# A change to a kernel

A Trainium2 kernel in raw Bass. Each change is traced through the code before it is run; then its result is given, and at the end why.

## The inputs

From the reference program:

~~~python
kernel_name = 'mk_gnn_resnorm_d4_gnn_r8_04a2d6'
~~~

The reference program's inputs, by name, type and shape:

~~~text
x: float32 [6250, 128]
src: int32 [206250]
dst: int32 [206250]
edge_attr_32: float32 [206250, 32]
edge_weight: float32 [206250]
L0_gnn_W1: float32 [128, 128]
L0_gnn_b1: float32 [128]
L0_gnn_W2: float32 [128, 128]
L0_gnn_b2: float32 [128]
L0_gnn_W3: float32 [128, 128]
L0_gnn_b3: float32 [128]
L1_gnn_Wq: float32 [128, 128]
L1_gnn_bq: float32 [128]
L1_gnn_Wk: float32 [128, 128]
L1_gnn_bk: float32 [128]
L1_gnn_Wv: float32 [128, 128]
L1_gnn_bv: float32 [128]
L1_gnn_We: float32 [32, 128]
L1_gnn_Wskip: float32 [128, 128]
L1_gnn_bskip: float32 [128]
L1_gnn_W1: float32 [128, 128]
L1_gnn_b1: float32 [128]
L1_gnn_W2: float32 [128, 128]
L1_gnn_b2: float32 [128]
L2_gnn_W_msg: float32 [128, 128]
L2_gnn_W_upd: float32 [128, 256]
L2_gnn_b_upd: float32 [128]
L3_gnn_W: float32 [128, 128]
L3_gnn_b: float32 [128]
~~~

## The kernel

This version passes the check below. Parts that the changes do not touch are left out, as marked.

~~~python
from contextlib import ExitStack
import concourse.bass as bass
from concourse import mybir
F32 = mybir.dt.float32
BF16 = mybir.dt.bfloat16
I32 = mybir.dt.int32
I16 = mybir.dt.int16
ALU = mybir.AluOpType
ACT = mybir.ActivationFunctionType
AX = mybir.AxisListType
P = 128
N_NODES = 6250
N_EDGES = 206250
WN = -(-N_NODES // P)
SLOTS = 16
HALF = SLOTS // 2
TILES = -(-(-(-N_EDGES // P)) // SLOTS) * SLOTS
ITERS = TILES // SLOTS
SUP = 4
GROUPS = TILES // SUP
# ... lines 21 to 26 stand in the diff
HC = 32
KV = 2 * P
YW = 2 * P + HEADS
GRP = 7
NG = WN // GRP
# ... lines 32 to 35 left out
LINEARS = ["conv1", "conv2", "conv3", "q", "qe", "k", "v", "attr_out", "skip", "mlp1", "mlp2",
           "msg", "upd_agg", "upd_h", "hyp"]
LIN = {n: i for i, n in enumerate(LINEARS)}
WEIGHTS = ["conv1", "conv2", "conv3", "q", "k", "v", "skip", "mlp1", "mlp2", "msg", "upd_agg", "upd_h", "hyp"]
BIASES = ["conv1", "conv2", "conv3", "q", "k", "v", "skip", "mlp1", "mlp2", "upd", "hyp"]
WI = {n: i for i, n in enumerate(WEIGHTS + ["qe", "attr_out"])}
# ... lines 42 to 45 left out
def build(nc, x_in, src_pt, dst_pt, dst_ext, wgt_pt, attr_pt, weights, we, we_t, biases, out):
    def dram(name, shape, dt):
        return nc.dram_tensor(name, shape, dt).ap()
    table = [dram(f"table{k}", (NPAD, P), F32) for k in range(5)]
    kv_table = dram("kv_table", (NPAD, KV), F32)
    v_edges = dram("v_edges", (P, TILES, P), F32)
    alpha_rows = dram("alpha_rows", (HEADS, EPAD), F32)
# ... lines 53 to 58 stand in the diff
        def sb(name, shape, dt):
            return ctx.enter_context(nc.sbuf_tensor(name, shape, dt))
        def sem(name):
            return ctx.enter_context(nc.semaphore(name))
        X = sb("X", [P, WN, P], F32)
        U0 = sb("U0", [P, TILES * HEADS], F32)
        U = U0[:, 0:WN * P].rearrange("p (w f) -> p w f", f=P)
        alpha = U0[:, :].rearrange("p (t h) -> p t h", h=HEADS)
        BIG = sb("BIG", [P, 19072], F32)
        B1 = BIG[:, 0:WN * P].rearrange("p (w f) -> p w f", f=P)
        B2 = BIG[:, WN * P:2 * WN * P].rearrange("p (w f) -> p w f", f=P)
# ... lines 70 to 83 stand in the diff
        sc_s = BIG[:, 0:HEADS * TILES].rearrange("p (h j) -> p h j", h=HEADS)
        sc_m = BIG[:, 6656:6656 + HEADS * TILES].rearrange("p (h j) -> p h j", h=HEADS)
        reset_f = BIG[:, 13120:13120 + TILES]
        reset_b = BIG[:, 13120 + TILES:13120 + 2 * TILES]
        d_cur = BIG[:, 13120 + 2 * TILES:13120 + 3 * TILES].bitcast(I32)
        sc_w = X
        iota_n = sb("iota_n", [P, NPAD], I16)
        src_i = sb("src_i", [P, TILES], I32)
        dst_f = sb("dst_f", [P, TILES], F32)
# ... lines 93 to 99 left out
        XT = work[:, GRP * P:2 * GRP * P].rearrange("p (g f) -> p g f", f=P)
        tmp7 = work[:, 2 * GRP * P:3 * GRP * P].rearrange("p (g f) -> p g f", f=P)
# ... lines 102 to 107 left out
        D = sb("D", [P, SUP, P], F32)
        a16 = sb("a16", [P, SUP * HEADS], F32)
        W = sb("W", [P, len(WI), P], F32)
        Bv = sb("Bv", [P, len(BI), P], F32)
        zeros = sb("zeros", [1, 512], F32)
        ones = sb("ones", [P, 1], F32)
        ident = sb("ident", [P, P], F32)
        thr = sb("thr", [P, 1], F32)
        thr_i = sb("thr_i", [P, 1], I32)
        negp = sb("negp", [P, WN], F32)
# ... lines 118 to 123 stand in the diff
        inorm = sb("inorm", [P, WN], F32)
        st = [sb(f"st{i}", [P, WN], F32) for i in range(6)]
        den = sb("den", [P, WN, HEADS], F32)
        fin8 = sb("fin8", [P, 16], F32)
        rowc = sb("rowc", [4, 4, 132], F32)
        cin = sb("cin", [P, 8], F32)
# ... lines 130 to 136 stand in the diff
        s_const = sem("s_const")
        s_dve = sem("s_dve")
        s_ask = sem("s_ask")
# ... lines 140 to 147 stand in the diff
        l_copied = sem("l_copied")
        l_product = sem("l_product")
        l_evac = sem("l_evac")
        l_split = sem("l_split")
        s_table = sem("s_table")
        s_slot = [sem(f"s_slot{j}") for j in range(SLOTS)]
        s_idx = sem("s_idx")
        PASSES = ["agg0", "agg1", "agg2", "agg3", "agg4"]
        p_tile = {k: sem("tile_ready_" + k) for k in PASSES + ["attA", "attC"]}
        p_hot = {k: [sem(f"hot_ready{j}_" + k) for j in range(SUP)] for k in PASSES + ["attC"]}
        p_used = {k: [sem(f"hot_used{j}_" + k) for j in range(SUP)] for k in PASSES + ["attC"]}
# ... lines 159 to 179 left out
        s_gate = sem("s_gate")
        block = ctx.enter_context(nc.Block())
        def tf_range(eng, w):
            t0 = eng.value_load(tf[0:1, bass.ds(w, 1)], min_val=0, max_val=GROUPS - 1)
            t1 = eng.value_load(tf[0:1, bass.ds(w + 1, 1)], min_val=0, max_val=GROUPS - 1)
# ... lines 185 to 188 left out
        def _(sp):
            n = [0]
            def load(dst, src):
                sp.dma_start(dst, src).then_inc(s_load, 16)
                n[0] += 16
# ... lines 194 to 200 stand in the diff
            for h in range(HEADS):
                r = slice(h * HC, (h + 1) * HC)
                sp.wait_ge(s_const, 1)
                load(W[r, WI["qe"], r], we_t[r, :])
# ... lines 205 to 208 left out
            sp.wait_ge(s_tf, 1)
            sp.dma_start(tf_dram, tf_ci[0:64, :]).then_inc(s_tables, 16)
            sp.wait_ge(s_tables, 16)
# ... lines 212 to 217 stand in the diff
                sp.dma_start(dst, U).then_inc(s_table, 16)
            def relay(k):
                base = gathered[0]
                with sp.Fori(0, ITERS) as i:
                    landed = sp.snap(i * 16 + (16 + base))
                    for j in range(SLOTS):
                        sp.wait_ge(s_slot[j], landed)
# ... lines 225 to 233 stand in the diff
            for h in range(2):
                sp.dma_start(primer[h], tf_ci[0:64, :]).then_inc(a_save[h], 16)
            base = gathered[0]
            gathered[0] += 16 * ITERS
            with sp.Fori(0, ITERS) as i:
                landed = sp.snap(i * 16 + (16 + base))
                loaded = sp.snap(i * 16 + 16)
                for h in range(2):
                    done = sp.value_load(group_done[0:1, bass.ds(i * RING + (h * 2 + 1), 1)],
                                         min_val=1, max_val=STEPS + 1)
                    sp.wait_ge(a_step, done)
                    sp.sem_inc(s_gate, 1)
# ... lines 246 to 256 left out
                    sp.sem_inc(p_tile["attA"], HALF // SUP)
# ... lines 258 to 277 left out
            for h in range(2):
                sp.wait_ge(a_save[h], (ITERS + 1) * 16)
            sp.dma_start(wgt, wgt_pt).then_inc(s_wgt, 16)
            with sp.Fori(0, ITERS) as i:
                loaded = sp.snap(i * 16 + 16)
                for h in range(2):
                    done = sp.value_load(group_done[0:1, bass.ds(i * RING + (h * 2 + 1), 1)],
                                         min_val=1, max_val=STEPS + 1)
                    sp.wait_ge(p_used["attC"][SUP - 1], done + 1)
                    sp.sem_inc(s_gate, 1)
                    hs = slice(h * HALF, (h + 1) * HALF)
                    sp.dma_start(ring2[:, hs, :], attr_pt[:, bass.ds(i * SLOTS + h * HALF, HALF), :]).then_inc(c_attr[h], 16)
                    sp.dma_start(G1[:, hs, :], v_edges[:, bass.ds(i * SLOTS + h * HALF, HALF), :]).then_inc(c_v[h], 16)
# ... lines 291 to 298 stand in the diff
            full = N_NODES // P
            rest = N_NODES - full * P
            sp.dma_start(out[0:full * P, :].rearrange("(w p) f -> p w f", p=P), X[:, 0:full, :]).then_inc(s_out, 16)
            sp.dma_start(out[full * P:N_NODES, :], X[0:rest, full, :]).then_inc(s_out, 16)
            sp.wait_ge(s_out, 32)
        @block.gpsimd
        def _(pool):
            g = nc.gpsimd
            g.memset(W[:, WI["qe"]:WI["attr_out"] + 1, :], 0.0).then_inc(s_const, 1)
            g.memset(zeros[:, :], 0.0).then_inc(s_const, 1)
            g.memset(ones[:, :], 1.0).then_inc(s_const, 1)
            g.memset(ident[:, :], 0.0).then_inc(s_const, 1)
            g.iota(iota_n[:, :], [[1, NPAD]], base=0, channel_multiplier=0).then_inc(s_const, 1)
            g.iota(thr_i[:, :], [[0, 1]], base=0, channel_multiplier=P).then_inc(s_const, 1)
# ... lines 313 to 319 stand in the diff
            pool.wait_ge(s_tf, 3)
            gathered = [0]
            def gathers(k, tab, width, writes):
                base = gathered[0]
                gathered[0] += 16 * ITERS
                pool.wait_ge(s_table, 16 * writes)
                ring = G1 if width == P else G2
                calls = base // 16 * 2
                with pool.Fori(0, ITERS) as i:
                    for h in range(2):
                        done = pool.value_load(group_done[0:1, bass.ds(i * RING + (h * 2 + 1), 1)],
                                               min_val=1, max_val=STEPS + 1)
                        pool.wait_ge(a_step if k == "attA" else p_used[k][SUP - 1], done)
                        pool.sem_inc(s_gate, 1)
                        if width == KV:
                            pool.wait_ge(a_save[h], i * 16 + 16)
                            pool.sem_inc(s_gate, 1)
                        g.tensor_copy(idx[:, h * HALF:(h + 1) * HALF],
                                      src_i[:, bass.ds(i * SLOTS + h * HALF, HALF)]).then_inc(s_idx, 1)
                        pool.wait_ge(s_idx, i * 2 + (h + 1 + calls))
                        pool.sem_inc(s_gate, 1)
                        for j in range(h * HALF, (h + 1) * HALF):
# ... lines 342 to 351 stand in the diff
                    s = te + w
                    pool.wait_ge(p_tile["attC"], te + 1)
                    pool.wait_ge(p_used["attC"][SUP - 1], s + 1)
                    pool.sem_inc(s_gate, 1)
                    eb = U0[:, bass.ds(te * (SUP * HEADS), SUP * HEADS)].rearrange("p (t h) -> p t h", h=HEADS)
                    at = ring2[:, :, :].rearrange("p a b -> p (a b)")[:, bass.ds((te % RING) * (SUP * HC), SUP * HC)]
                    yv = Y[:, bass.ds((s % 2) * (SUP * YW), SUP * YW)].rearrange("p (t f) -> p t f", f=YW)
                    for h in range(HEADS):
                        last = g.tensor_tensor(yv[:, :, P + h * HC:P + (h + 1) * HC],
# ... lines 361 to 379 stand in the diff
            def linear(name, wname=None):
                b = NG * lins[0]
                assert LIN[name] == lins[0]
                lins[0] += 1
                with pe.Fori(0, NG) as i:
                    pe.wait_ge(l_staged, i + (b + 1))
                    pe.wait_ge(l_copied, i + (b + 1))
                    for j in range(GRP):
                        last = t.transpose(psT[:, j * P:(j + 1) * P], stage[:, j, :], ident[:, :])
                    last.then_inc(l_transposed, 1)
                    pe.wait_ge(l_copied, i + (b + 2))
                    pe.wait_ge(l_evac, i + (b + 1))
                    for j in range(GRP):
                        last = t.matmul(psO[:, j * P:(j + 1) * P], XT[:, j, :], W[:, WI[wname or name], :],
                                        start=True, stop=True)
                    last.then_inc(l_product, 1)
            def windows(k, width, rhs, degree=False):
                with pe.Fori(0, WN) as w:
                    t0, t1 = tf_range(pe, w)
                    pe.wait_ge(p_bank[k], w + 1)
                    wide = width + 1 if degree else width
                    at = (w % 2) * 512
                    t.matmul(psA[:, bass.ds(at, wide)], zeros[0:1, 0:P], zeros[0:1, 0:wide], start=True, stop=False)
                    with pe.Fori(t0, t1 + 1) as tt:
                        s = tt + w
                        n_step = pe.snap(s + 1)
                        pe.wait_ge(p_tile[k], tt + 1)
                        if k == "attC":
                            pe.wait_ge(c_y, n_step)
                            pe.wait_ge(c_ya, n_step)
                        for j in range(SUP):
                            pe.wait_ge(p_hot[k][j], n_step)
                            if degree:
                                t.matmul(psA[:, bass.ds(at + width, 1)], D[:, j, :], ones[:, :], start=False, stop=False)
                            last = t.matmul(psA[:, bass.ds(at, width)], D[:, j, :], rhs(tt, s, j), start=False, stop=False)
                            last.then_inc(p_used[k][j], 1)
                    t.matmul(psA[:, bass.ds(at, wide)], zeros[0:1, 0:P], zeros[0:1, 0:wide], start=False, stop=True
# ... lines 417 to 426 stand in the diff
            linear("v")
            with pe.Fori(0, WN) as w:
                t0, t1 = tf_range(pe, w)
                qp = BIG[:, 0:WN * 384].bitcast(BF16)
                with pe.Fori(t0, t1 + 1) as tt:
# ... lines 432 to 434 left out
                    for j in range(SUP):
                        for k in range(3):
                            last = t.matmul(psA[:, bass.ds((s % 2) * 1024 + j * 256, 2 * P)],
# ... lines 438 to 449 left out
            for d in range(2):
# ... lines 451 to 454 left out
                t.transpose(psH[:, 2 * P:2 * P + 4], rowc[:, 2 + d, d:P + d], ident[0:4, 0:4]).then_inc(t_tr, 1)
            for b in range(TBLK):
# ... lines 457 to 461 left out
                for h in range(HEADS):
                    last = t.transpose(psT[:, (b % 2) * 512 + h * P:(b % 2) * 512 + h * P + nt],
                                       rows_t[0:nt, b, h, :], ident[0:nt, 0:nt])
                last.then_inc(t_tr, 1)
# ... lines 466 to 472 stand in the diff
            windows("agg4", P, ring_rhs)
        @block.scalar
        def _(act):
# ... lines 476 to 481 left out
            lins = [0]
            act.sem_inc(l_copied, 1)
            def linear():
                b = NG * lins[0]
                lins[0] += 1
                with act.Fori(0, NG) as i:
                    act.wait_ge(l_transposed, i + (b + 2))
                    act.wait_ge(l_product, i + (b + 1))
                    a.activation(XT[:, :, :], grp(psT), ACT.Copy).then_inc(l_copied, 1)
            def evacuate(k, width, dst, extra=None):
                act.sem_inc(p_bank[k], 2)
                with act.Fori(0, WN) as w:
                    act.wait_ge(p_win[k], w + 1)
                    if extra is not None:
# ... lines 496 to 509 stand in the diff
            with act.Fori(0, WN) as w:
                t0, t1 = tf_range(act, w)
                with act.Fori(t0, t1 + 1) as tt:
                    s = tt + w
                    act.wait_ge(p_tile["attA"], tt + 1)
                    act.wait_ge(a_qx, s + 1)
                    act.wait_ge(a_hot, s + 1)
                    a.activation(DTa[:, :], drow.rearrange("p a b -> p (a b)")[:, bass.ds((tt % RING) * (SUP * P), SUP * P)],
                                 ACT.Abs, bias=negp[:, bass.ds(w, 1)]).then_inc(a_abs, 1)
# ... lines 519 to 527 left out
            for b in range(TBLK):
                nt = min(P, TILES - b * P)
                act.wait_ge(t_tr, TBLK + 4 + b + 1)
                a.activation(alpha[:, b * P:b * P + nt, :].rearrange("p t h -> p h t"),
                             psT[:, (b % 2) * 512:(b % 2) * 512 + 512].rearrange("p (h c) -> p h c", h=HEADS)[:, :, 0:nt],
                             ACT.Copy).then_inc(t_cp, 1)
            evacuate("attC", YW, BIG)
            linear()
            linear()
            linear()
            on_ask(B1, B1, ACT.Tanh)
            linear()
# ... lines 540 to 546 stand in the diff
            on_ask(st[0][:, :], st[0][:, :], ACT.Sqrt)
            on_ask(st[2][:, :], st[2][:, :], ACT.Ln)
            linear()
            evacuate("agg4", P, U0)
# ... lines 551 to 554 left out
        def _(dve):
            v = nc.vector
            n = [0]
            def c(ins):
                n[0] += 1
                ins.then_inc(s_dve, 1)
                dve.wait_ge(s_dve, n[0])
            asks = [0]
            def ask(ins):
                asks[0] += 1
                ins.then_inc(s_ask, 1)
                if asks[0] < ASKS:
                    dve.wait_ge(s_reply, asks[0])
# ... lines 568 to 581 stand in the diff
            c(v.tensor_scalar(tmp_i[0:1, 0:GROUPS], tmp_i[0:1, 0:GROUPS], WN - 1, None, ALU.min))
            c(v.tensor_tensor(group_done[:, RING:], tmp_i[0:1, 0:GROUPS], iota_t, ALU.add))
# ... lines 584 to 601 stand in the diff
            dve.sem_inc(l_evac, 1)
            def linear(src, dst, bias=None, split=None):
                b = NG * lins[0]
                lins[0] += 1
                def put(i):
                    v.tensor_copy(stage[:, :, :], src[:, bass.ds(i * GRP, GRP), :]).then_inc(l_staged, 1)
                def take(i, k):
# ... lines 609 to 615 stand in the diff
                        else:
                            v.tensor_tensor(d, o, bb, ALU.add).then_inc(l_evac, 1)
                        return
                    if bias is None:
                        v.tensor_copy(tmp7[:, :, :], o).then_inc(l_split, 1)
                    else:
                        v.tensor_tensor(tmp7[:, :, :], o, bb, ALU.add).then_inc(l_split, 1)
                    base = split[1]
                    kk = base + k * 6 if isinstance(k, int) else k * 6 + base
                    dve.wait_ge(l_split, kk + 1)
                    if dst is not None and split[2]:
# ... lines 627 to 642 stand in the diff
                put(0)
                with dve.Fori(0, NG - 1) as i:
                    dve.wait_ge(l_transposed, i + (b + 2))
                    put(i + 1)
                    take(i, i)
                take(NG - 1, NG - 1)
                dve.wait_ge(l_evac, b + NG + 1)
            def seed(k):
                for j in range(SUP):
                    dve.sem_inc(p_used[k][j], 1)
            def one_hots(k, weighted=False):
                seed(k)
                with dve.Fori(0, WN) as w:
                    t0, t1 = tf_range(dve, w)
                    with dve.Fori(t0, t1 + 1) as tt:
                        s = tt + w
                        n_step = dve.snap(s + 1)
                        i0 = iota_n[:, bass.ds(w * P, P)]
                        for j in range(SUP):
                            dve.wait_ge(p_used[k][j], n_step)
                            at = bass.ds(tt * SUP + j, 1)
                            if weighted:
                                v.tensor_scalar(D[:, j, :], i0, dst_f[:, at], wgt[:, at],
                                                ALU.is_equal, ALU.mult).then_inc(p_hot[k][j], 1)
                            else:
                                v.tensor_scalar(D[:, j, :], i0, dst_f[:, at], None, ALU.is_equal).then_inc(p_hot[k][j], 1)
                dve.wait_ge(p_bank[k], WN + 2)
            def tt(o, x0, x1, op):
                c(v.tensor_tensor(o, x0, x1, op))
            def layernorm(y):
# ... lines 673 to 677 left out
                c(v.tensor_reduce(st[0][:, :], y, AX.X, ALU.add))
                ask(v.tensor_scalar(st[0][:, :], st[0][:, :], 1.0 / P, LN_EPS, ALU.mult, ALU.add))
                c(v.reciprocal(st[1][:, :], st[0][:, :]))
# ... lines 681 to 690 stand in the diff
                tt(U, U, bc(inorm[:, :], full), ALU.mult)
                tt(U, U, bias_full(f"conv{k + 1}"), ALU.add)
                if k < 2:
# ... lines 694 to 705 stand in the diff
            dve.sem_inc(a_hot, 1)
            dve.sem_inc(a_step, 1)
            with dve.Fori(0, WN) as w:
                t0, t1 = tf_range(dve, w)
                with dve.Fori(t0, t1 + 1) as te:
                    s = te + w
                    dve.wait_ge(p_tile["attA"], te + 1)
# ... lines 713 to 716 left out
                    at = ring2[:, :, :].rearrange("p a b -> p (a b)")[:, bass.ds((te % RING) * (SUP * HC), SUP * HC)]
# ... lines 718 to 794 left out
            for k in (1, 2):
# ... lines 796 to 798 left out
                c(v.tensor_scalar(B1, B1, 0.7978845608028654, None, ALU.mult))
                ask(v.tensor_tensor(B1, B1, B3, ALU.mult))
                c(v.tensor_scalar(B1, B1, 0.5, 0.5, ALU.mult, ALU.add))
# ... lines 802 to 809 stand in the diff
            c(v.tensor_scalar(U, U, 0.0, None, ALU.max))
            layernorm(U)
            tt(B1, X[:, :, :], X[:, :, :], ALU.mult)
# ... lines 813 to 856 left out
    extra = EPAD - N_EDGES
    dst = pad(a["dst"], extra, NO_NODE)
# ... lines 859 to 887 left out
~~~

## The check

Each version is built for the chip and then run in the instruction-level simulator with its race detector on. The run must end, and the outputs must be finite and agree with the reference within bounds. A version can fail by a data race, a semaphore race, a deadlock, NaN or inf, wrong values, a read of memory that it has not written, or a refusal by the build. The simulator fills memory that was never written with NaN and refuses most reads of bytes that still belong to an earlier tile.

## Change 1, to the kernel above

~~~diff
--- before.py
+++ after.py
@@ -21,6 +21,15 @@
 RING = SLOTS // SUP
 STEPS = GROUPS + WN - 1
 NPAD = WN * P
+BW = 16
+BN = NPAD // BW
+BCOL = BW * WN
+BHALF = BCOL // 2
+BSUP = 2
+BGROUPS = TILES // BSUP
+BSTEPS = BGROUPS + BN - 1
+BPB = P // BW
+HP = 3 * P + 2
 EPAD = TILES * P
 NO_NODE = 8191
 HEADS = 4
@@ -53,6 +62,8 @@
     ex_rows = dram("ex_rows", (HEADS, EPAD), F32)
     tf_dram = dram("tf_dram", (64, 1), I32)
     primer = dram("primer", (2, 64, 1), I32)
+    btf_dram = dram("btf_dram", (4 * P, 1), I32)
+    adj = dram("adj", (WN, P, NPAD), BF16)
     dst16 = dram("dst16", (1, EPAD), I16)
     ctx = ExitStack()
     with ctx:
@@ -70,14 +81,18 @@
         B3 = BIG[:, WN * YW:WN * YW + WN * P].rearrange("p (w f) -> p w f", f=P)
         qparts = BIG[:, 0:WN * 384].bitcast(BF16).rearrange("p (w k f) -> p w k f", k=3, f=2 * P)
         agg_y = BIG[:, 0:WN * YW].rearrange("p (w f) -> p w f", f=YW)
-        src_lo = BIG[:, 0:TILES]
-        src_hi = BIG[:, TILES:2 * TILES]
-        lo_hot = BIG[:, 4096:4096 + SLOTS * 64].bitcast(BF16).rearrange("p (s c) -> p s c", c=P)
-        hi_hot = BIG[:, 5120:5120 + SLOTS * 32].bitcast(BF16).rearrange("p (s c) -> p s c", c=64)
-        dq_i = BIG[:, 5888:5888 + TILES].bitcast(I32)
-        dlast_i = BIG[0:64, 8192:8192 + TILES].bitcast(I32)
-        dlast_f = BIG[0:64, 10240:10240 + TILES]
-        iota_t = BIG[0:1, 16384 + 1024:16384 + 1024 + GROUPS].bitcast(I32)
+        cols = BIG[:, 0:3 * TILES].rearrange("p (t k) -> p t k", k=3)
+        pair_hot = BIG[:, 4848:4848 + BSUP * BCOL // 2].bitcast(BF16).rearrange("p (j c) -> p j c", c=BCOL)
+        lo_hot = BIG[:, 5632:5632 + BSUP * 64].bitcast(BF16).rearrange("p (j c) -> p j c", c=P)
+        deg_hot = BIG[:, 5760:5760 + BSUP * 32].bitcast(BF16).rearrange("p (j c) -> p j c", c=64)
+        wtab = BIG[:, 5824:5824 + 2 * BN].rearrange("p (w k) -> p w k", k=2)
+        wtab_i = BIG[:, 6624:6624 + 2 * BN].bitcast(I32)
+        dq_i = BIG[:, 17424:17424 + TILES].bitcast(I32)
+        dlast_i = BIG[:, 8192:8192 + TILES].bitcast(I32)
+        dlast_f = BIG[:, 10240:10240 + TILES]
+        ADJ = BIG[:, 12800:12800 + NPAD].bitcast(BF16)
+        Hp = BIG[:, 0:WN * HP // 2].bitcast(BF16).rearrange("p (w f) -> p w f", f=HP)
+        iota_t = BIG[0:1, 7424:7424 + GROUPS].bitcast(I32)
         tmp_i = BIG[:, 12288:12288 + TILES].bitcast(I32)
         tmp_i2 = BIG[:, 14336:14336 + TILES].bitcast(I32)
         rows_t = BIG[:, 0:TBLK * 512].rearrange("p (b h c) -> p b h c", h=HEADS, c=P)
@@ -118,6 +133,13 @@
         negp_i = sb("negp_i", [P, WN], I32)
         tf_cnt = sb("tf_cnt", [P, 1], F32)
         tf_ci = sb("tf_ci", [P, 1], I32)
+        btf_cnt = sb("btf_cnt", [P, 8], F32)
+        btf_ci = sb("btf_ci", [P, 4], I32)
+        btf = sb("btf", [1, 4 * P], I32)
+        colt = sb("colt", [P, BSUP, 3], F32)
+        wof = sb("wof", [P, 2], F32)
+        pair_f32 = BIG[:, 4848:4848 + BGROUPS]
+        zeros_b = sb("zeros_b", [1, BHALF], BF16)
         tf = sb("tf", [1, 64], I32)
         group_done = sb("group_done", [1, RING + GROUPS], I32)
         onorm = sb("onorm", [P, WN], F32)
@@ -130,7 +152,7 @@
         psA = ctx.enter_context(nc.psum_tensor("psA", [P, 2048], F32))
         psT = ctx.enter_context(nc.psum_tensor("psT", [P, 1024], F32))
         psO = ctx.enter_context(nc.psum_tensor("psO", [P, 1024], F32))
-        psH = psA[:, 0:512]
+        psH = psO[:, 0:512]
         def grp(ps):
             return ps[:, 0:GRP * P].rearrange("p (g f) -> p g f", f=P)
         s_load = sem("s_load")
@@ -140,8 +162,18 @@
         s_reply = sem("s_reply")
         s_tf = sem("s_tf")
         s_tables = sem("s_tables")
-        s_hot = sem("s_hot")
-        s_hist = sem("s_hist")
+        b_hot = [sem(f"b_hot{j}") for j in range(BSUP)]
+        b_used = [sem(f"b_used{j}") for j in range(BSUP)]
+        b_win = sem("b_win")
+        b_bank = sem("b_bank")
+        b_block = sem("b_block")
+        b_stored = sem("b_stored")
+        b_deg = sem("b_deg")
+        b_wof = sem("b_wof")
+        b_colt = sem("b_colt")
+        d_block = [sem(f"d_block{j}") for j in range(2)]
+        d_read = [sem(f"d_read{j}") for j in range(2)]
+        d_sum = [sem(f"d_sum{j}") for j in range(2)]
         s_misc = sem("s_misc")
         l_staged = sem("l_staged")
         l_transposed = sem("l_transposed")
@@ -194,7 +226,7 @@
             load(src_i[:, :], src_pt)
             load(dst_f[:, :].bitcast(I32), dst_pt)
             load(dq_i, dst_ext[1:1 + EPAD].rearrange("(q j) -> q j", q=P))
-            load(dlast_i, dst_pt[P - 1:P, :].partition_broadcast(64).rearrange("a b c -> a (b c)"))
+            load(dlast_i, dst_pt[P - 1:P, :].partition_broadcast(P).rearrange("a b c -> a (b c)"))
             load(X[:, :, :], x_in.rearrange("(w p) f -> p w f", p=P))
             for k, wt in enumerate(weights):
                 load(W[:, k, :], wt)
@@ -212,6 +244,35 @@
             sp.dma_start(tf[0:1, :], tf_dram.rearrange("a b -> b a")).then_inc(s_tables, 16)
             sp.wait_ge(s_tf, 2)
             sp.dma_start(dst16.rearrange("a (q j) -> (a q) j", q=P), BIG[:, 16384:16384 + TILES // 2].bitcast(I16)).then_inc(s_tables, 16)
+            sp.wait_ge(s_tf, 3)
+            for k in range(4):
+                sp.dma_start(btf_dram[k * P:(k + 1) * P, :], btf_ci[:, k:k + 1]).then_inc(s_tables, 16)
+            sp.wait_ge(s_tables, 112)
+            sp.dma_start(btf[0:1, :], btf_dram.rearrange("a b -> b a")).then_inc(s_tables, 16)
+            sp.dma_start(primer[0], tf_ci[0:64, :]).then_inc(b_stored, 32)
+            with sp.Fori(0, WN) as b:
+                sp.wait_ge(b_block, b + 1)
+                sp.wait_ge(b_stored, b * 16 + 32)
+                sp.sem_inc(s_gate, 1)
+                sp.dma_start(adj[bass.ds(b, 1), :, :].rearrange("a p n -> (a p) n"), ADJ[:, bass.ds((b % 2) * NPAD, NPAD)]).then_inc(b_stored, 16)
+            sp.wait_ge(b_stored, WN * 16 + 32)
+            dense = [0]
+            def blocks_in():
+                n = dense[0]
+                dense[0] += 1
+                even, odd = (WN + 1) // 2, WN // 2
+                for par in range(2):
+                    if n:
+                        sp.wait_ge(d_read[par], n * (odd if par else even))
+                    sp.dma_start(ADJ[:, par * NPAD:(par + 1) * NPAD], adj[par]).then_inc(d_block[par], 16)
+                with sp.Fori(1, odd) as i:
+                    for par in range(2):
+                        sp.wait_ge(d_read[par], i + n * (odd if par else even))
+                        sp.sem_inc(s_gate, 1)
+                        sp.dma_start(ADJ[:, par * NPAD:(par + 1) * NPAD],
+                                     adj[bass.ds(i * 2 + par, 1), :, :].rearrange("a p n -> (a p) n")).then_inc(d_block[par], 16)
+                sp.wait_ge(d_read[0], odd + n * even)
+                sp.dma_start(ADJ[:, 0:NPAD], adj[WN - 1]).then_inc(d_block[0], 16)
             gathered = [0]
             def table_write(lin, dst):
                 sp.wait_ge(l_evac, NG * (LIN[lin] + 1) + 1)
@@ -225,9 +286,8 @@
                         if j % SUP == SUP - 1:
                             sp.sem_inc(p_tile[k], 1)
                 gathered[0] += 16 * ITERS
-            for k, lin in enumerate(["conv1", "conv2", "conv3"]):
-                table_write(lin, table[k].rearrange("(w p) f -> p w f", p=P))
-                relay(f"agg{k}")
+            for _ in range(3):
+                blocks_in()
             kvw = kv_table.rearrange("(w p) f -> p w f", p=P)
             table_write("k", kvw[:, :, 0:P])
             table_write("v", kvw[:, :, P:KV])
@@ -291,8 +351,8 @@
                     sp.wait_ge(c_attr[h], loaded)
                     sp.wait_ge(c_v[h], loaded)
                     sp.sem_inc(p_tile["attC"], HALF // SUP)
-            table_write("msg", table[3].rearrange("(w p) f -> p w f", p=P))
-            relay("agg3")
+            sp.wait_ge(l_evac, NG * (LIN["msg"] + 1) + 1)
+            blocks_in()
             table_write("hyp", table[4].rearrange("(w p) f -> p w f", p=P))
             relay("agg4")
             sp.wait_ge(s_ask, ASKS)
@@ -313,7 +373,10 @@
             g.iota(negp_i[:, :], [[-P, WN]], base=0, channel_multiplier=-1).then_inc(s_const, 1)
             g.iota(iota_t, [[1, GROUPS]], base=2, channel_multiplier=0).then_inc(s_const, 1)
             g.memset(group_done[:, 0:RING], 1).then_inc(s_const, 1)
-            pool.wait_ge(s_const, 9)
+            g.memset(zeros_b[:, :], 0.0).then_inc(s_const, 1)
+            g.iota(wtab_i[:, 0:BN], [[BCOL, BN]], base=0, channel_multiplier=0).then_inc(s_const, 1)
+            g.iota(wtab_i[:, BN:2 * BN], [[64, BN]], base=0, channel_multiplier=0).then_inc(s_const, 1)
+            pool.wait_ge(s_const, 12)
             g.affine_select(out=ident[:, :], in_=ident[:, :], compare_op=ALU.not_equal, fill=1.0,
                             base=0, pattern=[[-1, P]], channel_multiplier=1).then_inc(s_const, 1)
             pool.wait_ge(s_load, LOADS * 16)
@@ -342,10 +405,7 @@
                             g.indirect_dma_start(out=ring[:, j, :], out_offset=None, in_=tab,
                                                  in_offset=bass.IndirectOffsetOnAxis(ap=idx[:, j:j + 1], axis=0)
                                                  ).then_inc(s_slot[j], 16)
-            gathers("agg0", table[0], P, 1)
-            gathers("agg1", table[1], P, 2)
-            gathers("agg2", table[2], P, 3)
-            gathers("attA", kv_table, KV, 5)
+            gathers("attA", kv_table, KV, 2)
             with pool.Fori(0, WN) as w:
                 t0, t1 = tf_range(pool, w)
                 with pool.Fori(t0, t1 + 1) as te:
@@ -361,19 +421,49 @@
                                                at.rearrange("p (t c) -> p t c", c=HC),
                                                eb[:, :, h:h + 1].to_broadcast([P, SUP, HC]), ALU.mult)
                     last.then_inc(c_ya, 1)
-            gathers("agg3", table[3], P, 6)
-            gathers("agg4", table[4], P, 7)
+            gathers("agg4", table[4], P, 3)
         @block.tensor
         def _(pe):
             t = nc.tensor
-            pe.wait_ge(s_const, 10)
+            pe.wait_ge(s_const, 13)
             pe.wait_ge(s_load, LOADS * 16)
-            t.matmul(psH[:, 0:64], zeros[0:1, 0:P], zeros[0:1, 0:64], start=True, stop=False)
-            with pe.Fori(0, ITERS) as i:
-                for j in range(SLOTS):
-                    pe.wait_ge(s_hot, i * (2 * SLOTS) + 2 * (j + 1))
-                    t.matmul(psH[:, 0:WN], lo_hot[:, j, :], hi_hot[:, j, 0:WN], start=False, stop=False).then_inc(s_hist, 1)
-            t.matmul(psH[:, 0:64], zeros[0:1, 0:P], zeros[0:1, 0:64], start=False, stop=True).then_inc(s_hist, 1)
+            pe.wait_ge(s_tables, 128)
+            t.matmul(psH[:, 0:64], zeros_b[0:1, 0:P], zeros_b[0:1, 0:64], start=True, stop=False)
+            with pe.Fori(0, BN) as w:
+                t0 = pe.value_load(btf[0:1, bass.ds(w, 1)], min_val=0, max_val=BGROUPS - 1)
+                t1 = pe.value_load(btf[0:1, bass.ds(w + 1, 1)], min_val=0, max_val=BGROUPS - 1)
+                pe.wait_ge(b_bank, w + 1)
+                at = [bass.ds((w % 2) * 1024 + q * 512, BHALF) for q in range(2)]
+                for q in range(2):
+                    t.matmul(psA[:, at[q]], zeros_b[0:1, 0:P], zeros_b[0:1, 0:BHALF], start=True, stop=False)
+                with pe.Fori(t0, t1 + 1) as tt:
+                    n_step = pe.snap(tt + w + 1)
+                    for j in range(BSUP):
+                        pe.wait_ge(b_hot[j], n_step)
+                        for q in range(2):
+                            t.matmul(psA[:, at[q]], lo_hot[:, j, :], pair_hot[:, j, q * BHALF:(q + 1) * BHALF], start=False, stop=False)
+                        t.matmul(psH[:, 0:64], lo_hot[:, j, :], deg_hot[:, j, :], start=False, stop=False).then_inc(b_used[j], 1)
+                for q in range(2):
+                    last = t.matmul(psA[:, bass.ds((w % 2) * 1024 + q * 512, 2)], zeros_b[0:1, 0:P], zeros_b[0:1, 0:2], start=False, stop=True)
+                last.then_inc(b_win, 1)
+            t.matmul(psH[:, 0:64], zeros_b[0:1, 0:P], zeros_b[0:1, 0:64], start=False, stop=True).then_inc(b_deg, 1)
+            dense = [0]
+            def adjacency_product(k):
+                n = dense[0]
+                dense[0] += 1
+                even, odd = (WN + 1) // 2, WN // 2
+                wide = 3 * P + (1 if k == 0 else 0)
+                def block_of(par, i, base, first):
+                    pe.wait_ge(d_block[par], i * 16 + (base + 1) * 16)
+                    pe.wait_ge(d_sum[par], i + (base + 1))
+                    for c in range(WN):
+                        last = t.matmul(psA[:, par * 512:par * 512 + wide], ADJ[:, par * NPAD + c * P:par * NPAD + (c + 1) * P],
+                                        Hp[:, c, 0:wide], start=(c == 0), stop=(c == WN - 1))
+                    last.then_inc(d_read[par], 1)
+                with pe.Fori(0, odd) as i:
+                    block_of(0, i, n * even, False)
+                    block_of(1, i, n * odd, False)
+                block_of(0, odd, n * even, False)
             lins = [0]
             pe.sem_inc(l_transposed, 1)
             pe.sem_inc(l_product, 1)
@@ -417,10 +507,9 @@
                              ).then_inc(p_win[k], 1)
             def ring_rhs(tt, s, j):
                 return G[:, bass.ds((tt % RING) * (SUP * P) + j * P, P)]
-            pe.wait_ge(s_tables, 48)
             for k, name in enumerate(["conv1", "conv2", "conv3"]):
                 linear(name)
-                windows(f"agg{k}", P, ring_rhs, degree=(k == 0))
+                adjacency_product(k)
             linear("q")
             linear("qe")
             linear("k")
@@ -466,7 +555,7 @@
             windows("attC", YW, lambda tt, s, j: Y[:, bass.ds((s % 2) * (SUP * YW) + j * YW, YW)])
             for name in ["attr_out", "skip", "mlp1", "mlp2", "msg"]:
                 linear(name)
-            windows("agg3", P, ring_rhs)
+            adjacency_product(3)
             linear("upd_agg")
             linear("upd_h")
             linear("hyp")
@@ -496,14 +585,23 @@
                         a.activation(extra[:, bass.ds(w, 1)], psA[:, bass.ds((w % 2) * 512 + width, 1)], ACT.Copy)
                     a.activation(dst[:, bass.ds(w * width, width)], psA[:, bass.ds((w % 2) * 512, width)], ACT.Copy
                                  ).then_inc(p_bank[k], 1)
+            act.wait_ge(s_tables, 128)
+            act.sem_inc(b_bank, 2)
+            with act.Fori(0, WN) as b:
+                act.wait_ge(b_stored, b * 16 + 16)
+                blk = ADJ[:, bass.ds((b % 2) * NPAD, NPAD)].rearrange("p (h d) -> p h d", d=P)
+                for k in range(BPB):
+                    act.wait_ge(b_win, b * BPB + (k + 1))
+                    ps = psA[:, (k % 2) * 1024:(k % 2) * 1024 + 1024].rearrange("p (q c) -> p q c", q=2)[:, :, 0:BHALF]
+                    a.activation(blk[:, :, k * BW:(k + 1) * BW].rearrange("p h (q d) -> p h q d", q=2),
+                                 ps.rearrange("p q (d h) -> p h q d", h=WN), ACT.Copy).then_inc(b_bank, 1)
+                act.wait_ge(b_bank, b * BPB + (BPB + 2))
+                act.sem_inc(b_block, 1)
             on_ask(st[0][:, :], st[0][:, :], ACT.Sqrt)
             linear()
-            evacuate("agg0", P, U0, extra=inorm)
             on_ask(st[0][:, :], st[0][:, :], ACT.Sqrt)
             linear()
-            evacuate("agg1", P, U0)
             linear()
-            evacuate("agg2", P, U0)
             on_ask(st[0][:, :], st[0][:, :], ACT.Sqrt)
             for _ in range(4):
                 linear()
@@ -540,7 +638,6 @@
             on_ask(B1, B1, ACT.Tanh)
             on_ask(st[0][:, :], st[0][:, :], ACT.Sqrt)
             linear()
-            evacuate("agg3", P, U0)
             linear()
             linear()
             on_ask(st[0][:, :], st[0][:, :], ACT.Sqrt)
@@ -568,14 +665,14 @@
             def bc(ap, shape):
                 return ap.unsqueeze(2).to_broadcast(shape)
             full = [P, WN, P]
-            dve.wait_ge(s_const, 10)
+            dve.wait_ge(s_const, 13)
             dve.wait_ge(s_load, LOADS * 16)
             c(v.tensor_copy(thr[:, :], thr_i[:, :]))
             c(v.tensor_copy(negp[:, :], negp_i[:, :]))
             c(v.tensor_scalar(tf_cnt[:, :], thr[:, :], float(NPAD), float(NO_NODE), ALU.is_ge, ALU.mult))
             c(v.tensor_tensor(thr[:, :], thr[:, :], tf_cnt[:, :], ALU.add))
             c(v.tensor_copy(dlast_f, dlast_i))
-            c(v.tensor_scalar(tmp_i2[0:64, 0:GROUPS].bitcast(F32), dlast_f[:, SUP - 1::SUP], thr[0:64, :], None, ALU.is_lt, ALU.add, accum_out=tf_cnt[0:64, :]))
+            c(v.tensor_scalar(tmp_i2[0:64, 0:GROUPS].bitcast(F32), dlast_f[0:64, SUP - 1::SUP], thr[0:64, :], None, ALU.is_lt, ALU.add, accum_out=tf_cnt[0:64, :]))
             c(v.tensor_scalar(tf_cnt[0:64, :], tf_cnt[0:64, :], float(GROUPS - 1), None, ALU.min))
             v.tensor_copy(tf_ci[0:64, :], tf_cnt[0:64, :]).then_inc(s_tf, 1)
             c(v.tensor_scalar(tmp_i[0:1, 0:GROUPS], dlast_i[0:1, SUP - 1::SUP], 7, None, ALU.arith_shift_right))
@@ -584,18 +681,45 @@
             c(v.tensor_copy(tmp_i2, dst_f[:, :].bitcast(I32)))
             c(v.tensor_copy(dst_f[:, :], tmp_i2))
             v.tensor_copy(BIG[:, 16384:16384 + TILES // 2].bitcast(I16), dq_i).then_inc(s_tf, 1)
+            for k in range(4):
+                c(v.tensor_scalar(btf_cnt[:, 4 + k:5 + k], thr_i[:, :], 1.0 / BPB, float(k * NPAD // WN * BW), ALU.mult, ALU.add))
+                c(v.tensor_scalar(tf_cnt[:, :], btf_cnt[:, 4 + k:5 + k], float(NPAD), float(NO_NODE), ALU.is_ge, ALU.mult))
+                c(v.tensor_tensor(btf_cnt[:, 4 + k:5 + k], btf_cnt[:, 4 + k:5 + k], tf_cnt[:, :], ALU.add))
+                c(v.tensor_scalar(pair_f32, dlast_f[:, BSUP - 1::BSUP], btf_cnt[:, 4 + k:5 + k], None, ALU.is_lt, ALU.add,
+                                  accum_out=btf_cnt[:, k:k + 1]))
+            c(v.tensor_scalar(btf_cnt[:, 0:4], btf_cnt[:, 0:4], float(BGROUPS - 1), None, ALU.min))
+            v.tensor_copy(btf_ci[:, :], btf_cnt[:, 0:4]).then_inc(s_tf, 1)
+            c(v.tensor_copy(wtab.rearrange("p w k -> p k w"), wtab_i.rearrange("p (k w) -> p k w", k=2)))
             c(v.tensor_scalar(tmp_i, src_i[:, :], P - 1, None, ALU.bitwise_and))
-            c(v.tensor_copy(src_lo, tmp_i))
-            c(v.tensor_scalar(tmp_i2, src_i[:, :], 7, None, ALU.arith_shift_right))
-            c(v.tensor_copy(src_hi, tmp_i2))
-            dve.sem_inc(s_tf, 1)
-            dve.sem_inc(s_hist, 1)
-            with dve.Fori(0, ITERS) as i:
-                for j in range(SLOTS):
-                    dve.wait_ge(s_hist, i * SLOTS + 1)
-                    v.tensor_scalar(lo_hot[:, j, :], iota_n[:, 0:P], src_lo[:, bass.ds(i * SLOTS + j, 1)], None, ALU.is_equal).then_inc(s_hot, 1)
-                    v.tensor_scalar(hi_hot[:, j, :], iota_n[:, 0:64], src_hi[:, bass.ds(i * SLOTS + j, 1)], None, ALU.is_equal).then_inc(s_hot, 1)
-            dve.wait_ge(s_hist, TILES + 2)
+            c(v.tensor_copy(cols[:, :, 1], tmp_i))
+            c(v.tensor_scalar(tmp_i, src_i[:, :], 7, None, ALU.arith_shift_right))
+            c(v.tensor_copy(tmp_i.bitcast(F32), tmp_i))
+            c(v.tensor_scalar(cols[:, :, 0], dst_f[:, :], float(WN), None, ALU.mult))
+            c(v.tensor_tensor(cols[:, :, 0], cols[:, :, 0], tmp_i.bitcast(F32), ALU.add))
+            c(v.tensor_copy(tmp_i2, dst_f[:, :]))
+            c(v.tensor_scalar(tmp_i2, tmp_i2, 4, None, ALU.arith_shift_right))
+            c(v.tensor_scalar(cols[:, :, 2], tmp_i2, 64.0, None, ALU.mult))
+            c(v.tensor_tensor(cols[:, :, 2], cols[:, :, 2], tmp_i.bitcast(F32), ALU.add))
+            dve.wait_ge(s_tables, 128)
+            for j in range(BSUP):
+                dve.sem_inc(b_used[j], 1)
+            with dve.Fori(0, BN) as w:
+                t0 = dve.value_load(btf[0:1, bass.ds(w, 1)], min_val=0, max_val=BGROUPS - 1)
+                t1 = dve.value_load(btf[0:1, bass.ds(w + 1, 1)], min_val=0, max_val=BGROUPS - 1)
+                v.tensor_copy(wof[:, :], wtab[:, bass.ds(w, 1), :].rearrange("p a k -> p (a k)")).then_inc(b_wof, 1)
+                dve.wait_ge(b_wof, w + 1)
+                with dve.Fori(t0, t1 + 1) as tt:
+                    n_step = dve.snap(tt + w + 1)
+                    v.tensor_copy(colt[:, :, :], cols[:, bass.ds(tt * BSUP, BSUP), :]).then_inc(b_colt, 1)
+                    dve.wait_ge(b_colt, n_step)
+                    for j in range(BSUP):
+                        dve.wait_ge(b_used[j], n_step)
+                        v.tensor_scalar(lo_hot[:, j, :], iota_n[:, 0:P], colt[:, j, 1:2], None, ALU.is_equal)
+                        v.tensor_scalar(deg_hot[:, j, :], iota_n[:, 0:64], wof[:, 1:2], colt[:, j, 2:3], ALU.add, ALU.is_equal)
+                        v.tensor_scalar(pair_hot[:, j, :], iota_n[:, 0:BCOL], wof[:, 0:1], colt[:, j, 0:1], ALU.add, ALU.is_equal
+                                        ).then_inc(b_hot[j], 1)
+            dve.wait_ge(b_deg, 1)
+            c(v.memset(Hp[:, :, 3 * P:HP], 1.0))
             ask(v.tensor_scalar(st[0][:, :], psH[:, 0:WN], 1.0, None, ALU.max))
             c(v.reciprocal(onorm[:, :], st[0][:, :]))
             lins = [0]
@@ -609,7 +733,7 @@
                     dve.wait_ge(l_product, i + (b + 2))
                     o = grp(psO)
                     bb = None if bias is None else Bv[:, BI[bias], :].unsqueeze(1).to_broadcast([P, GRP, P])
-                    d = dst[:, bass.ds(i * GRP, GRP), :]
+                    d = None if dst is None else dst[:, bass.ds(i * GRP, GRP), :]
                     if split is None:
                         if bias is None:
                             v.tensor_copy(d, o).then_inc(l_evac, 1)
@@ -627,16 +751,19 @@
                         v.tensor_copy(d, tmp7[:, :, :]).then_inc(l_split, 1)
                     else:
                         dve.sem_inc(l_split, 1)
+                    def part_of(q):
+                        if split[3]:
+                            return Hp[:, bass.ds(i * GRP, GRP), q * P:(q + 1) * P]
+                        return qparts[:, bass.ds(i * GRP, GRP), q, split[0]:split[0] + P]
                     for q in range(2):
-                        part = qparts[:, bass.ds(i * GRP, GRP), q, split[0]:split[0] + P]
+                        part = part_of(q)
                         v.tensor_copy(part, tmp7[:, :, :]).then_inc(l_split, 1)
                         dve.wait_ge(l_split, kk + 3 + 2 * q)
                         if q == 0:
                             v.tensor_tensor(tmp7[:, :, :], tmp7[:, :, :], part, ALU.subtract).then_inc(l_split, 1)
                             dve.wait_ge(l_split, kk + 4)
                         else:
-                            last = v.tensor_tensor(qparts[:, bass.ds(i * GRP, GRP), 2, split[0]:split[0] + P],
-                                                   tmp7[:, :, :], part, ALU.subtract)
+                            last = v.tensor_tensor(part_of(2), tmp7[:, :, :], part, ALU.subtract)
                     last.then_inc(l_split, 1)
                     dve.wait_ge(l_split, kk + 6)
                     dve.sem_inc(l_evac, 1)
@@ -681,10 +808,30 @@
                 tt(X[:, :, :], X[:, :, :], bc(st[1][:, :], full), ALU.mult)
             def bias_full(b):
                 return Bv[:, BI[b], :].unsqueeze(1).to_broadcast(full)
+            dense = [0]
+            def block_sums(k):
+                n = dense[0]
+                dense[0] += 1
+                even, odd = (WN + 1) // 2, WN // 2
+                if n == 0:
+                    for par in range(2):
+                        dve.sem_inc(d_sum[par], 1)
+                def take_block(par, i, base, b):
+                    dve.wait_ge(d_read[par], i + (base + 1))
+                    ps = psA[:, par * 512:par * 512 + 3 * P].rearrange("p (k f) -> p f k", k=3)
+                    if k == 0:
+                        v.tensor_copy(inorm[:, bass.ds(b, 1)], psA[:, par * 512 + 3 * P:par * 512 + 3 * P + 1])
+                    v.tensor_reduce(U[:, bass.ds(b, 1), :].rearrange("p a f -> p (a f)"), ps, AX.X, ALU.add).then_inc(d_sum[par], 1)
+                with dve.Fori(0, odd) as i:
+                    take_block(0, i, n * even, i * 2)
+                    take_block(1, i, n * odd, i * 2 + 1)
+                take_block(0, odd, n * even, WN - 1)
+                dve.wait_ge(d_sum[0], (n + 1) * even + 1)
+                dve.wait_ge(d_sum[1], (n + 1) * odd + 1)
             tt(U, X[:, :, :], bc(onorm[:, :], full), ALU.mult)
             for k in range(3):
-                linear(U, U)
-                one_hots(f"agg{k}")
+                linear(U, None, split=(0, 6 * NG * k, False, True))
+                block_sums(k)
                 if k == 0:
                     ask(v.tensor_scalar(st[0][:, :], inorm[:, :], 1.0, None, ALU.max))
                     c(v.reciprocal(inorm[:, :], st[0][:, :]))
@@ -694,12 +841,12 @@
                     c(v.tensor_scalar(U, U, 0.0, None, ALU.max))
                     tt(U, U, bc(onorm[:, :], full), ALU.mult)
             layernorm(U)
-            linear(X[:, :, :], U, bias="q", split=(0, 0, True))
-            linear(U, U, split=(P, 6 * NG, False))
+            linear(X[:, :, :], U, bias="q", split=(0, 18 * NG, True, False))
+            linear(U, U, split=(P, 24 * NG, False, False))
             linear(X[:, :, :], U, bias="k")
-            dve.wait_ge(s_table, 16 * 4)
+            dve.wait_ge(s_table, 16)
             linear(X[:, :, :], U, bias="v")
-            dve.wait_ge(s_table, 16 * 5)
+            dve.wait_ge(s_table, 32)
             c(v.memset(U0[:, :], 0.0))
             dve.sem_inc(a_qfree, 2)
             dve.sem_inc(a_qx, 2)
@@ -802,8 +949,8 @@
                 tt(B3, B3, B1, ALU.mult)
             tt(U, U, B3, ALU.add)
             layernorm(U)
-            linear(X[:, :, :], U)
-            one_hots("agg3")
+            linear(X[:, :, :], None, split=(0, 30 * NG, False, True))
+            block_sums(3)
             linear(U, U)
             linear(X[:, :, :], B1, bias="upd")
             tt(U, U, B1, ALU.add)
~~~

### Trace

1. The diff, hunk by hunk.
   - Constants: BN=392, BCOL=784, BHALF=392, BGROUPS=808, BPB=8, HP=386.
   - DRAM: `btf_dram`, `adj` (49,128,6272) bf16.
   - BIG views: `cols`, `pair_hot`, `lo_hot`, `deg_hot`, `wtab`, `wtab_i`, `ADJ`, `Hp`; `dq_i`, `dlast_*` and `iota_t` moved or widened.
   - New tiles: `btf_cnt`, `btf_ci`, `btf`, `colt`, `wof`, `zeros_b`. `psH` moves to psO.
   - Semaphores: `s_hot`/`s_hist` go; `b_*` and `d_*` come.
   - SP: table export, adjacency stores, `blocks_in` replaces four relays.
   - Pool: more constants (s_const 12, then 13), four gathers removed.
   - PE: histogram replaced by pair windows; `adjacency_product` replaces agg0 to agg3 windows.
   - ACT: block evacuation into ADJ; four `evacuate` calls removed.
   - DVE: btf counts, one-hots, split `linear` into Hp, `block_sums` replaces `one_hots`.

2. BIG layout, in floats: cols 0..4848, pair_hot ..5632, lo_hot ..5760, deg_hot ..5824, wtab ..6608, wtab_i 6624..7408, iota_t 7424..7828, dlast_i 8192..9808, dlast_f 10240..11856, tmp_i 12288..13904, tmp_i2 14336..15952, dst16 staging 16384..17192, dq_i 17424..19040, ADJ 12800..19072. `pair_f32` 4848..5656 touches pair_hot and lo_hot, but its users finish under `c` before the one-hots. ACT writes ADJ only after `b_win`, which follows DVE's last use of tmp_i. The dst16 DMA is inside `s_tables` 48, and ACT waits for 128. The layout holds.

3. Is the `s_tables` arithmetic right? tf store 16, tf load 32, dst16 48, four btf stores 112, btf load 128. The waits at 112 and 128 match full totals.

4. Window table. Threshold k is 128p/8 + 2048k = 16(p+128k), so entry w is 16w. Entry 392 is 6272+8191, count 808, clamped to 807. `btf[w+1]` reaches index 392 of 512. Step tt+w rises by one across a window border because t1 of w equals t0 of w+1. Both DVE and PE run these loops, so b_hot/b_used with seed 1 agree for step 0 (wait 1), a middle step and the last (807+391, wait 1199).

5. Pair encoding: iota + 784w == 49·dst + src_hi, with dst=16w+d, gives column 49d+src_hi. Values stay below 2^24. The two pointer scalars are both F32. Padding at 8191 maps to window 511, never built. Degree uses 64w+hi likewise. ACT reads `(d h)` with h=49 and writes `h, q, d`; dloc=8q+d. The mapping is exact, and small counts survive bf16.

6. Bank traffic: window w uses psA floats (w%2)*1024 and +512, 392 each, inside one bank each. PE waits `b_bank` w+1 with seed 2: w=2 needs 3, the evacuation of window 0. ACT's block end waits 8b+10 = 2+8(b+1). The closing matmul names only 2 columns; last_mm behaves like flag 0 according to the Trainium skill's PSUM page, and it adds zero.

7. Stores: primer adds 32. SP waits 32 at b=0 and 48 at b=1. ACT waits 16, 32, 48 at b=2; 48 is store 0 complete, which freed half 0. The last wait 49*16+32 covers everything. An increment of 32 is a multiple of 16, a form the DMA page describes.

8. WAR on `colt`/`wof`: does the next copy overwrite scalars still in use? Both accesses are on DVE, whose queue is strict FIFO with the next op held behind the drain, and each write is followed by `wait_ge(b_colt, n_step)` or `b_wof` before being read. Quiet.

9. First product, n=0. PE waits d_block[0] ≥ 16 and d_sum[0] ≥ 1. `dve.sem_inc(d_sum[par], 1)` sits in `block_sums`, after `linear` ended with `dve.wait_ge(l_evac, b + NG + 1)`. So all Hp writes precede PE's reads. The ones columns were memset under `c`. psA is free since SP passed the last `b_stored`. d_sum[0] ends at 1+25=26, d_sum[1] at 1+24=25.

10. Second product, n=1. PE needs d_block[0] ≥ (25+1)*16 = 416 and d_sum[0] ≥ 26. The 26 was reached at the end of product 0, before conv2's `linear` began. Does d_block carry the missing order? Before its first two loads, SP's `blocks_in` for n=1 waits only `d_read[0]` ≥ 25 and `d_read[1]` ≥ 24, both product 0 counts. It reloads ADJ while conv2's linear is under way, reaching 416 with no view of Hp.

11. Does PE's own `linear` supply the order? For i=6 it waits `l_evac` ≥ 6+b+1, b=7, so 14: seed 1, conv1's 7, and conv2 groups 0..5. It then issues the last seven matmuls with `last.then_inc(l_product, 1)` and the loop ends. The next PE lines are the d_block and d_sum waits of step 10. DVE's `take(6)` starts only after that l_product, copies psO to tmp7, then writes `Hp[:, 42:49, ...]` in three parts. PE's c=0..41 reads are ordered by l_evac; c=42..48 read Hp blocks 42..48 with nothing ordering them after these DVE writes.

12. Could an ACT link save it? ACT's wait on `l_product` and its `l_copied` increment feed only linear; PE waits for the last l_copied before its product, not after. `adjacency_product` and `linear` on PE are printed whole, and no l_evac wait follows. The removed `one_hots` used to carry this: PE waited `p_hot`, which DVE raised after `linear` returned, and SP's `table_write` waited l_evac. For n=3 the diff does put `sp.wait_ge(l_evac, NG * (LIN["msg"] + 1) + 1)` before `blocks_in()`; for n=1 and 2 nothing equivalent stands.

13. Remaining places. `take_block` reads banks 0 and 1 after d_read, and PE rewrites after d_sum; inorm's copy precedes the reduce on the same queue. Column 384 gives the in-degree, 385 floats fit a bank. Split bases 0, 42, 84, then 18, 24, 30 times NG match six increments per group. Table waits of 16 and 32 and gathers 2 and 3 fit the reduced writes. New SBUF is about 3 KB; the total cannot be formed because tile declarations are left out.

14. Weighing: the adjacency build and product 0 look ordered. The first break is conv2: PE's reads of Hp blocks 42..48 against DVE's last split writes, unordered on every run even where timing happens to favour DVE. conv3 repeats it. Stale values would be a consequence, but a race detector should meet the conflict first. Forecast: a data race on Hp in SBUF.

Verdict before the run: it fails with a data race (chance of passing: 6 in 100).

### Result

The version failed with a semaphore race.

~~~text
SemaphoreRace: Activation (I-5065) waits for semaphore $114 b_stored >= 16, which can be met part-way through SP (I-106) (incremented it to 32): on hardware the wait may pass before all of it has landed.
~~~

## Why change 1 failed

Another version passed the same check. Against the failing version (the hunks that bear on the fault; one other is left out):

~~~diff
--- before.py
+++ after.py
@@ -167,7 +167,7 @@
         b_win = sem("b_win")
         b_bank = sem("b_bank")
         b_block = sem("b_block")
-        b_stored = sem("b_stored")
+        b_stored = [sem(f"b_stored{j}") for j in range(2)]
         b_deg = sem("b_deg")
         b_wof = sem("b_wof")
         b_colt = sem("b_colt")
@@ -249,13 +249,18 @@
                 sp.dma_start(btf_dram[k * P:(k + 1) * P, :], btf_ci[:, k:k + 1]).then_inc(s_tables, 16)
             sp.wait_ge(s_tables, 112)
             sp.dma_start(btf[0:1, :], btf_dram.rearrange("a b -> b a")).then_inc(s_tables, 16)
-            sp.dma_start(primer[0], tf_ci[0:64, :]).then_inc(b_stored, 32)
-            with sp.Fori(0, WN) as b:
-                sp.wait_ge(b_block, b + 1)
-                sp.wait_ge(b_stored, b * 16 + 32)
-                sp.sem_inc(s_gate, 1)
-                sp.dma_start(adj[bass.ds(b, 1), :, :].rearrange("a p n -> (a p) n"), ADJ[:, bass.ds((b % 2) * NPAD, NPAD)]).then_inc(b_stored, 16)
-            sp.wait_ge(b_stored, WN * 16 + 32)
+            for par in range(2):
+                sp.dma_start(primer[par], tf_ci[0:64, :]).then_inc(b_stored[par], 16)
+            with sp.Fori(0, WN // 2) as i:
+                for par in range(2):
+                    sp.wait_ge(b_block, i * 2 + (par + 1))
+                    sp.sem_inc(s_gate, 1)
+                    sp.dma_start(adj[bass.ds(i * 2 + par, 1), :, :].rearrange("a p n -> (a p) n"),
+                                 ADJ[:, par * NPAD:(par + 1) * NPAD]).then_inc(b_stored[par], 16)
+            sp.wait_ge(b_block, WN)
+            sp.dma_start(adj[WN - 1], ADJ[:, 0:NPAD]).then_inc(b_stored[0], 16)
+            sp.wait_ge(b_stored[0], ((WN + 1) // 2 + 1) * 16)
+            sp.wait_ge(b_stored[1], (WN // 2 + 1) * 16)
             dense = [0]
             def blocks_in():
                 n = dense[0]
@@ -460,6 +465,7 @@
                         last = t.matmul(psA[:, par * 512:par * 512 + wide], ADJ[:, par * NPAD + c * P:par * NPAD + (c + 1) * P],
                                         Hp[:, c, 0:wide], start=(c == 0), stop=(c == WN - 1))
                     last.then_inc(d_read[par], 1)
+                pe.wait_ge(l_evac, NG * lins[0] + 1)
                 with pe.Fori(0, odd) as i:
                     block_of(0, i, n * even, False)
                     block_of(1, i, n * odd, False)
@@ -587,16 +593,21 @@
                                  ).then_inc(p_bank[k], 1)
             act.wait_ge(s_tables, 128)
             act.sem_inc(b_bank, 2)
-            with act.Fori(0, WN) as b:
-                act.wait_ge(b_stored, b * 16 + 16)
-                blk = ADJ[:, bass.ds((b % 2) * NPAD, NPAD)].rearrange("p (h d) -> p h d", d=P)
+            def block_out(par, i):
+                act.wait_ge(b_stored[par], i * 16 + 16)
+                done = i * 2 * BPB + par * BPB
+                blk = ADJ[:, par * NPAD:(par + 1) * NPAD].rearrange("p (h d) -> p h d", d=P)
                 for k in range(BPB):
-                    act.wait_ge(b_win, b * BPB + (k + 1))
+                    act.wait_ge(b_win, done + (k + 1))
                     ps = psA[:, (k % 2) * 1024:(k % 2) * 1024 + 1024].rearrange("p (q c) -> p q c", q=2)[:, :, 0:BHALF]
                     a.activation(blk[:, :, k * BW:(k + 1) * BW].rearrange("p h (q d) -> p h q d", q=2),
                                  ps.rearrange("p q (d h) -> p h q d", h=WN), ACT.Copy).then_inc(b_bank, 1)
-                act.wait_ge(b_bank, b * BPB + (BPB + 2))
+                act.wait_ge(b_bank, done + (BPB + 2))
                 act.sem_inc(b_block, 1)
+            with act.Fori(0, WN // 2) as i:
+                for par in range(2):
+                    block_out(par, i)
+            block_out(0, WN // 2)
             on_ask(st[0][:, :], st[0][:, :], ACT.Sqrt)
             linear()
             on_ask(st[0][:, :], st[0][:, :], ACT.Sqrt)
@@ -703,13 +714,17 @@
             dve.wait_ge(s_tables, 128)
             for j in range(BSUP):
                 dve.sem_inc(b_used[j], 1)
+            dve.sem_inc(b_hot[BSUP - 1], 1)
             with dve.Fori(0, BN) as w:
                 t0 = dve.value_load(btf[0:1, bass.ds(w, 1)], min_val=0, max_val=BGROUPS - 1)
                 t1 = dve.value_load(btf[0:1, bass.ds(w + 1, 1)], min_val=0, max_val=BGROUPS - 1)
+                dve.wait_ge(b_hot[BSUP - 1], t0 + w + 1)
                 v.tensor_copy(wof[:, :], wtab[:, bass.ds(w, 1), :].rearrange("p a k -> p (a k)")).then_inc(b_wof, 1)
                 dve.wait_ge(b_wof, w + 1)
+                dve.sem_inc(s_gate, 1)
                 with dve.Fori(t0, t1 + 1) as tt:
                     n_step = dve.snap(tt + w + 1)
+                    dve.wait_ge(b_hot[BSUP - 1], n_step)
                     v.tensor_copy(colt[:, :, :], cols[:, bass.ds(tt * BSUP, BSUP), :]).then_inc(b_colt, 1)
                     dve.wait_ge(b_colt, n_step)
                     for j in range(BSUP):
~~~

The primer `sp.dma_start(primer[0], tf_ci[0:64, :]).then_inc(b_stored, 32)` takes `b_stored` from 0 to 32 in one DMA. ACT's first trip runs `act.wait_ge(b_stored, b * 16 + 16)` with b=0, so it waits for 16, half of that increment. The message gives the rule: a wait may not be met part-way through one DMA's increment. The Trainium skill's DMA page agrees that only the full count means landed, and says that an excess above 16 is added separately.

The other counts hold. ACT's b=1 waits 32, and b=2 waits 48. SP waits `b * 16 + 32` before each store, so store 1 starts only when store 0 has brought the count to 48.

The repair makes `b_stored` a pair, gives each primer 16, and has ACT wait `i * 16 + 16` per half. Each wait then meets a full increment, and ACT's wait before it fills a half again keeps one DMA in flight per semaphore. That cures it by construction.

On a chip this early pass is harmless (not run). The primer reads `tf_ci` and writes `primer[0]`, while ACT then writes the first ADJ half, which no store has yet read. Only the checker objects here.

The trace in hindsight. Step 7 went wrong. It listed "primer adds 32" and "ACT waits 16" side by side, then accepted the increment because 32 "is a multiple of 16". It never asked whether each wait equals a total reached by whole increments; 16 lies strictly between 0 and 32, as the two printed lines show. Step 14 then put the break at conv2, long after this first ACT wait.

Step 8 also closed too soon. Within a window, the next `colt` copy is issued with no wait on the earlier one-hots that read `colt`; `b_wof` and `b_colt` are each waited for only after their own copy. The drain is no visibility fence according to the Trainium skill. The passing version adds waits on `b_hot[BSUP - 1]` before both copies.

Steps 10 to 12 stand in the code: for conv2 nothing orders PE's reads of Hp blocks 42 to 48 after DVE's writes. No run shows it. The passing version lacks the fault, having `pe.wait_ge(l_evac, NG * lins[0] + 1)`, which is 15 for conv2.

To carry over. When a change seeds a DMA semaphore with an increment above 16, list the totals after each whole increment and check that every wait, above all the first trip's, names one of them.
